# A change to a kernel

A Trainium2 kernel in raw Bass. Each change is traced through the code before it is run; then its result is given, and at the end why.

## The inputs

The reference program's inputs, by name, type and shape:

~~~text
x: float32 [100000, 128]
src: int32 [25000]
dst: int32 [25000]
edge_attr_50: float32 [25000, 50]
edge_weight: float32 [25000]
L0_gnn_W_n2m: float32 [128, 64]
L0_gnn_W_edge: float32 [50, 64]
L0_gnn_W_q: float32 [64, 64]
L0_gnn_b_q: float32 [64]
L0_gnn_W_k: float32 [64, 64]
L0_gnn_b_k: float32 [64]
L0_gnn_W_v: float32 [64, 64]
L0_gnn_b_v: float32 [64]
L0_gnn_W_e: float32 [64, 64]
L0_gnn_W_skip: float32 [64, 64]
L0_gnn_b_skip: float32 [64]
L0_gnn_W_beta: float32 [192, 1]
L0_gnn_W_m2n: float32 [64, 128]
L1_gnn_w1: float32 [128, 128]
L1_gnn_w2: float32 [128, 128]
L1_gnn_b: float32 [128]
~~~

## The kernel

This version passes the check below. Parts that the changes do not touch are left out, as marked.

~~~python
from contextlib import ExitStack
import concourse.bass as bass
from concourse import mybir
F32 = mybir.dt.float32
BF16 = mybir.dt.bfloat16
I32 = mybir.dt.int32
ALU = mybir.AluOpType
ACT = mybir.ActivationFunctionType
AX_X = mybir.AxisListType.X
P = 128
D = 128
DM = 64
R = 50
H = 4
C = DM // H
NJ = 4
GN = NJ * P
U = 4
EPS = 1e-5
TOP = 88.0
FAR = 1e38
NZ = 3
NP = 1
QSCALE = 1.0 / C ** 0.5
def wait(eng, sem, value):
    if not (isinstance(value, int) and value <= 0):
        eng.wait_ge(sem, value)
def live(k, lag, n):
    return not isinstance(k, int) or 0 <= k - lag < n
def back(k, u, it, lag):
    return k - lag, (u - lag) % U, it + (u - lag) // U
def uses(n, slot):
    return -(-(n - slot) // U)
def run_steps(eng, n, lag, step):
    first, whole = max(1, -(-lag // U)), (n - 1) // U
    for k in range(first * U):
        step(k, k % U, k // U)
    with eng.Fori(first, whole) as it:
        for u in range(U):
            step(it * U + u, u, it)
    for k in range(whole * U, n + lag):
        step(k, k % U, k // U)
def gnn_kernel(nc, x, xT, src, dst, ea, eaT, ew, w_n2mT, w_edgeT, w_q, b_q, w_k, b_k, w_v, b_v,
               w_e, w_skip, b_skip, w_beta, w_m2n, w_1, w_2, b_1, out):
    N = x.shape[0]
    E = src.shape[1]
    T = -(-E // (P * U)) * U
    EP = P * T
    G = -(-N // (GN * U)) * U
    assert G == T and G * GN - N < GN and EP - E < T
    VLAST = T - (EP - E)
    T2 = T // 2
    T4 = T // NJ
    G1 = T2 // 2
    GC = G1 + 8
    UV = 12
    h_tab = nc.dram_tensor("h_tab", (N, D), F32, kind="Internal").ap()
    h_two = nc.dram_tensor("h_two", (GC * GN, D), F32, kind="Internal").ap()
    hd_scr = nc.dram_tensor("hd_scr", (T2, P, 2 * D), F32, kind="Internal").ap()
    dst_tab = nc.dram_tensor("dst_s", (EP + 2, 1), I32, kind="Internal").ap()
    ea_s = nc.dram_tensor("ea_s", (EP, R), F32, kind="Internal").ap()
    ea_t = ea_s.rearrange("(p t) r -> p t r", p=P)
    eaT_s = nc.dram_tensor("eaT_s", (T2, R, 2 * P), F32, kind="Internal").ap()
    src_tab = nc.dram_tensor("src_s", (E, 1), I32, kind="Internal").ap()
    ew_tab = nc.dram_tensor("ew_s", (E, 1), F32, kind="Internal").ap()
    dst_s, src_s, ew_s = (tab.rearrange("n a -> a n") for tab in (dst_tab, src_tab, ew_tab))
    with ExitStack() as ctx:
        def sb(name, shape, dt=F32):
            return ctx.enter_context(nc.sbuf_tensor(name, shape, dt))
        def sem(name):
            return ctx.enter_context(nc.semaphore(name))
        pt = ctx.enter_context(nc.psum_tensor("pt", [P, 2, 512], F32))
        pk = ctx.enter_context(nc.psum_tensor("pk", [P, 2, 512], F32))
        pd = ctx.enter_context(nc.psum_tensor("pd", [P, 2, NJ, 256], F32))
# ... lines 75 to 78 left out
        agg = xdT_all
# ... lines 80 to 82 left out
        def scan_part(first, n):
            return scan_buf[:, H * first:H * (first + n)].rearrange("p (h t) -> p h t", h=H)
# ... lines 85 to 91 left out
        psame = pfar
        ones_t = sb("ones_t", [P, T])
        ew_t = sb("ew_t", [P, T])
        gidx = sb("gidx", [P, T, 2], I32)
        sidx = sb("sidx", [P, T], I32)
        ring_a = sb("ring_a", [P, U, D])
        ring_b = sb("ring_b", [P, U, D])
        pair = sb("pair", [P, 2, 2 * D])
        carg = pair[:, 0, 0:D]
        ea_in = sb("ea_in", [P, 1, R])
        q_sb = sb("q_sb", [P, 2, DM])
        prod = sb("prod", [P, 2, DM])
        o3 = sb("o3", [P, 2, 2 * DM])
        xg = sb("xg", [P, U, GN])
        hd_own = sb("hd_own", [P, 2 * D])
        hd2 = [ring_a[:, 0:2, :].rearrange("p a f -> p (a f)"), ring_a[:, 2:4, :].rearrange("p a f -> p (a f)"),
               ring_b[:, 2:4, :].rearrange("p a f -> p (a f)"), hd_own[:, :]]
        stats_b = sb("stats_b", [P, U, 2, 3])
        lv_b = sb("lv_b", [P, U, 2])
        rs_b = sb("rs_b", [P, U, 2])
        nb_b = sb("nb_b", [P, U, 2])
        xgT = scan_buf[:, 0:U * GN].rearrange("p (u n) -> p u n", u=U)
        hpre = sb("hpre", [P, U, GN])
        hpre_b = scan_buf[:, 2 * GN:4 * GN].rearrange("p (u n) -> p u n", u=U)
        hout_own = sb("hout", [P, 2, GN])
        hout = [hout_own[:, 0, :], hout_own[:, 1, :],
                scan_buf[:, U * GN:(U + 1) * GN], scan_buf[:, (U + 1) * GN:(U + 2) * GN]]
        idx2 = sb("idx2", [P, U, 2], I32)
        em = sb("em", [P, 2, NJ])
        ep = sb("ep", [P, 2, NJ])
        beta = sb("beta", [P, 2, NJ])
# ... lines 123 to 126 left out
        def rs_of(ju, i):
            return rs[:, ju, i // 2, i % 2:i % 2 + 1]
        def nb_of(ju, i):
            return nb[:, ju, i // 2, i % 2:i % 2 + 1]
        def mean_of(ju, i):
            return stats[:, ju, i // 2, i % 2, 1:2]
        ident = sb("ident", [P, P])
# ... lines 134 to 137 left out
        r_o = sb("r_o", [P, 2, 2 * D + 1])
# ... lines 139 to 166 left out
        CH = EP // 8
# ... lines 168 to 180 left out
        cumT = hpre[:, 1, 0:P + 1]
        carm = sb("carm", [P, H])
        carn = sb("carn", [P, DM + H])
        S = {n: sem(n) for n in (
            "w_in", "fill_e", "pad_in", "ea_cp", "z_cp", "edge_in", "edge_in2", "padded", "id0", "id1", "fills", "gp_fill", "wprod", "wcopy",
            "rows", "r_o", "rows_in", "dsteps", "issued", "drops", "drop_in", "checked", "ordered",
            "g_all", "g_iota", "g_rank", "ranked", "g_one", "g_ea", "g_out", "g_back", "g_turn",
            "t_a", "xsT_a", "kv_a", "q_a", "v_a", "pr_a", "al_a",
            "mm_d1", "cl_d1", "em_d1", "ep_d1", "be_d1", "pre_d1", "bn_d1", "lv_d1", "rs_d1", "nb_d1", "na_d1",
            "sc", "sc_pe", "sc_act",
            "os_b1", "t_b1", "oT_b1", "mm_b1", "cl_b1", "em_b1", "xb_b1", "ep_b1", "be_b1", "pre_b1", "bn_b1",
            "lv_b1", "rs_b1", "h_b1", "na_b1",
            "h_cp", "agg_b2", "run_b2", "t_d2", "hT_d2", "mm_d2", "u_d2", "bn_d2", "lv_d2", "rs_d2", "out_d2", "na_d2",
            "ag_c", "t_c", "tc_c", "mm_c", "u_c", "bn_c", "lv_c", "rs_c", "z_c")}
        ring = {n: [sem(f"{n}{u}") for u in range(U)] for n in (
            "xs_in", "xd_in", "ea_in", "xg_in", "xgT_in", "h_st",
            "hd_st", "h_sc", "hs_in", "hg_in", "z_st", "hd_in", "z_sc")}
        last = T // U * 16
        n0 = N - GN
        def node0(g):
            return n0 if isinstance(g, int) and g == G - 1 else g * GN
        def rows_of(tab, g):
            b = node0(g)
            if isinstance(b, int):
                return tab[b:b + GN, :].rearrange("(p j) f -> p (j f)", j=NJ)
            return tab[bass.ds(b, GN), :].rearrange("(p j) f -> p (j f)", j=NJ)
        def store_group(eng, tab, st, j, ju):
            if isinstance(j, int) and j == G - 1:
                for q in range(U):
                    eng.wait_ge(ring[st][q], last - (16 if q == ju else 0))
            eng.dma_start(rows_of(tab, j), hout[ju]).then_inc(ring[st][ju], 16)
        val_row = val[:, :, :, :].rearrange("p h c t -> p (h c t)")
        hv_in = [sem(f"hv_in{i}") for i in range(UV)]
        def h_rows(g):
            if g < G1:
                return xg[:, g % U, :]
            i = (g - G1) % UV
            return val_row[:, i * GN:(i + 1) * GN]
        def h_sem(g):
            return ring["hg_in"][g % U] if g < G1 else hv_in[(g - G1) % UV]
        def h_uses(g):
            return 16 * (g // U + 1) if g < G1 else 16 * ((g - G1) // UV + 1)
        def bank_of(g):
            return (g - G1 + 1) % 2 if g >= G1 else 0
        block = ctx.enter_context(nc.Block())
        @block.sync
        def _(sp):
# ... lines 228 to 239 left out
            sp.dma_start(ew_t[0:P - 1, :], ew[0:1, 0:(P - 1) * T].rearrange("a (p t) -> (a p) t", t=T))\
                .then_inc(S["edge_in"], 16)
            sp.dma_start(ew_t[P - 1:P, 0:VLAST], ew[0:1, (P - 1) * T:E]).then_inc(S["edge_in"], 16)
            sp.wait_ge(S["drops"], 1)
            sp.dma_start(drop_row, drop_p).then_inc(S["drop_in"], 16)
            sp.wait_ge(S["rows"], 1)
            for i in range(3):
                sp.dma_start(bias3[i:i + 1, :], brow_b[0:1, i, :]).then_inc(S["rows_in"], 16)
            sp.wait_ge(S["r_o"], 1)
            sp.dma_start(r_o[DM:P, 1, :], r_o[0:DM, 0, :]).then_inc(S["rows_in"], 16)
            sp.wait_ge(S["ea_cp"], 16)
            sp.wait_ge(S["ordered"], 1)
            def step_a(k, u, it):
                if live(k, 0, T):
                    if u % 2 == 0:
                        wait(sp, S["kv_a"], k - 2)
                        sp.dma_start(pair[0:R, u // 2, :], eaT_s[k // 2, :, :] if isinstance(k, int)
                                     else eaT_s[bass.ds(it * 2 + u // 2, 1), :, :].rearrange("a r n -> (a r) n"))\
                            .then_inc(ring["ea_in"][u // 2], 16)
                    wait(sp, S["pre_d1"], k - U + 1)
                    sp.dma_start(xg[:, u, :], rows_of(x, k)).then_inc(ring["xg_in"][u], 16)
                    wait(sp, S["mm_d1"], k - U + 1)
                    sp.dma_start(xgT[:, u, :], xT[k, :, :] if isinstance(k, int)
                                 else xT[bass.ds(k, 1), :, :].rearrange("a p n -> (a p) n"))\
                        .then_inc(ring["xgT_in"][u], 16)
                if live(k, 2 * U, T):
                    j, ju, _ = back(k, u, it, 2 * U)
                    wait(sp, S["na_d1"], j + 1)
                    store_group(sp, h_tab, "h_st", j, ju)
            run_steps(sp, T, 2 * U, step_a)
            for q in range(U):
                sp.wait_ge(ring["h_st"][q], last)
            def load_h(g):
                if U <= g < G1:
                    sp.wait_ge(S["u_d2"], g - U + 1)
                elif g >= G1 + UV:
                    sp.wait_ge(S["u_d2"], g - UV + 1)
                if g == G1:
                    sp.wait_ge(S["os_b1"], T2)
                if g == GC:
                    for q in range(U):
                        sp.wait_ge(ring["h_sc"][q], 32 * uses(T2, q))
                sp.dma_start(h_rows(g), rows_of(h_two if g < GC else h_tab, g)).then_inc(h_sem(g), 16)
            for g in range(GC):
                sp.dma_start(rows_of(h_two, g), rows_of(h_tab, g)).then_inc(S["h_cp"], 16)
            sp.wait_ge(S["h_cp"], 16 * GC)
            sp.wait_ge(S["mm_d1"], G)
# ... lines 287 to 289 left out
            for s in range(T2 + 5):
                j, g = s - 5, s // 2 + 2
                if j >= 0:
                    sp.wait_ge(S["h_b1"], j + 1)
                    sp.wait_ge(S["na_b1"], j + 1)
                    sp.dma_start(hd_scr[j, :, :], hd2[j % U]).then_inc(ring["hd_st"][j % U], 16)
                if s % 2 == 1 and U <= g < G1:
                    load_h(g)
            for g in range(G1, G):
                load_h(g)
            for q in range(U):
                sp.wait_ge(ring["hd_st"][q], 16 * uses(T2, q))
            for q in range(T4):
                u = q % U
                if q >= U:
                    sp.wait_ge(S["u_c"], q - U + 1)
                sp.dma_start(xg[:, u, :].rearrange("p (a n) -> p a n", a=2),
                             hd_scr[2 * q:2 * q + 2, :, :].rearrange("a p n -> p a n"))\
                    .then_inc(ring["hd_in"][u], 16)
            for q in range(U):
                sp.wait_ge(ring["z_st"][q], last)
                sp.wait_ge(ring["z_sc"][q], NJ * 16 * uses(T4, q))
        @block.gpsimd
        def _(gp):
            gp.memset(ident[:, :], 0.0).then_inc(S["id0"], 1)
            gp.wait_ge(S["id0"], 1)
            gp.affine_select(out=ident[:, :], in_=ident[:, :], compare_op=ALU.not_equal, fill=1.0, base=0,
# ... lines 317 to 319 left out
            with gp.If(unsorted > 0):
                gp.wait_ge(S["z_cp"], 16)
                gp.wait_ge(S["ea_cp"], 16)
                gp.dma_start(dst_all.bitcast(I32), dst_s[0:1, 1:EP + 1].to_broadcast([P, EP])).then_inc(S["g_all"], 16)
                gp.iota(jrow.bitcast(I32), [[1, CH]], base=0, channel_multiplier=0).then_inc(S["g_iota"], 1)
                gp.iota(eidx.bitcast(I32), [[1, T]], base=0, channel_multiplier=T).then_inc(S["g_iota"], 1)
                gp.memset(ea_in[:, 0, :], 0.0).then_inc(S["g_one"], 1)
                gp.wait_ge(S["g_one"], 1)
                gp.wait_ge(S["ranked"], 1)
                top_edge, top_place = gp.to_reg(E - 1), gp.to_reg(E)
                def send(t, last_row, seen):
# ... lines 331 to 333 left out
                    if last_row:
                        gp.dma_start(ea_in[P - 1:P, 0, :], ea[bass.ds(t + (P - 1) * T, 1), :]).then_inc(S["g_ea"], 16)
                    gp.tensor_copy(idx2[:, 0, 0:1], col(rank_i)).then_inc(S["g_one"], 1)
                    gp.tensor_copy(idx2[:, 0, 1:2], col(rank1_i)).then_inc(S["g_one"], 1)
                    gp.tensor_copy(one_dst.bitcast(I32), col(d_int[0])).then_inc(S["g_one"], 1)
                    gp.tensor_copy(one_src.bitcast(I32), col(s_int)).then_inc(S["g_one"], 1)
                    gp.tensor_copy(one_ew, col(ew_t)).then_inc(S["g_one"], 1)
                    gp.wait_ge(S["g_one"], 1 + 5 * (t + 1))
                    gp.wait_ge(S["g_ea"], seen + (32 if last_row else 16))
# ... lines 343 to 358 left out
                gp.dma_start(ew_t[0:P - 1, :], ew_s[0:1, 0:(P - 1) * T].rearrange("a (p t) -> (a p) t", t=T))\
                    .then_inc(S["g_back"], 16)
                gp.dma_start(ew_t[P - 1:P, 0:VLAST], ew_s[0:1, (P - 1) * T:E]).then_inc(S["g_back"], 16)
                for i, shift in enumerate((1, 0, 2)):
                    gp.dma_start(d_int[i], dst_s[0:1, shift:shift + EP].rearrange("a (p t) -> (a p) t", t=T))\
                        .then_inc(S["g_back"], 16)
                with gp.Fori(0, T2) as q:
                    for i in range(2):
# ... lines 367 to 369 left out
                        gp.dma_start(eaT_s[bass.ds(q, 1), :, i * P:(i + 1) * P].rearrange("a r p -> p (a r)"),
                                     ea_in[:, 0, :], allow_slow_non_contiguous=True).then_inc(S["g_turn"], 16)
                        gp.wait_ge(S["g_turn"], q * 64 + (32 * i + 32))
                gp.wait_ge(S["g_back"], 7 * 16)
# ... lines 374 to 376 left out
            for k in range(T):
# ... lines 378 to 380 left out
                gp.indirect_dma_start(out=ring_a[:, u, :], out_offset=None, in_=x[:, :],
                                      in_offset=bass.IndirectOffsetOnAxis(ap=gidx[:, k, 0:1], axis=0))\
                    .then_inc(ring["xs_in"][u], 16)
                gp.indirect_dma_start(out=ring_b[:, u, :], out_offset=None, in_=x[:, :],
                                      in_offset=bass.IndirectOffsetOnAxis(ap=gidx[:, k, 1:2], axis=0))\
                    .then_inc(ring["xd_in"][u], 16)
            for q in range(U):
                gp.wait_ge(ring["h_st"][q], last)
            gp.wait_ge(S["h_cp"], 16 * GC)
            for k in range(T2):
                u = k % U
                gp.wait_ge(S["h_b1"], k + 1)
                gp.wait_ge(S["na_b1"], k + 1)
                for i in range(2):
                    gp.indirect_dma_start(out=h_tab[:, :],
                                          out_offset=bass.IndirectOffsetOnAxis(ap=sidx[:, 2 * k + i:2 * k + i + 1], axis=0),
                                          in_=hd2[u][:, i * D:(i + 1) * D], in_offset=None, bounds_check=top_row,
                                          oob_is_err=False).then_inc(ring["h_sc"][u], 16)
            for q in range(U):
                gp.wait_ge(ring["h_sc"][q], 32 * uses(T2, q))
            gp.wait_ge(S["t_a"], T)
            gp.wait_ge(S["mm_b1"], T2)
            for q in range(U):
                gp.wait_ge(ring["hd_st"][q], 16 * uses(T2, q))
            for k in range(T + 3):
                if k < T:
                    u = k % U
                    if k >= U:
                        gp.wait_ge(S["agg_b2"], k - U + 1)
                    gp.indirect_dma_start(out=ring_a[:, u, :], out_offset=None, in_=h_tab[:, :],
                                          in_offset=bass.IndirectOffsetOnAxis(ap=gidx[:, k, 0:1], axis=0))\
                        .then_inc(ring["hs_in"][u], 16)
                j = k - 3
                if j >= 0:
                    gp.wait_ge(ring["hs_in"][j % U], 16 * (j // U + 1))
                    gp.tensor_tensor(agg[:, j, :], ring_a[:, j % U, :], ew_t[:, j:j + 1].to_broadcast([P, D]),
                                     ALU.mult).then_inc(S["agg_b2"], 1)
            for q in range(U):
                gp.wait_ge(ring["z_st"][q], last)
                gp.wait_ge(ring["hs_in"][q], last)
            for k in range(T):
                q, i = k // NJ, k % NJ
                if i == 0:
                    gp.wait_ge(S["z_c"], q + 1)
                gp.indirect_dma_start(out=out[:, :],
                                      out_offset=bass.IndirectOffsetOnAxis(ap=sidx[:, k:k + 1], axis=0),
                                      in_=hout[q % U][:, i * D:(i + 1) * D], in_offset=None, bounds_check=top_row,
                                      oob_is_err=False).then_inc(ring["z_sc"][q % U], 16)
        @block.tensor
        def _(pe):
            pe.wait_ge(S["w_in"], 16 * 16)
            pe.matmul(pk[:, 0, 0:3 * DM], n2mT, kvq_w, start=True, stop=True).then_inc(S["wprod"], 1)
            pe.matmul(pk[0:R, 1, 0:DM], edgeT, e_w, start=True, stop=True).then_inc(S["wprod"], 1)
            pe.matmul(pt[0:DM, 0, 0:P], skip_w, n2mT, start=True, stop=True).then_inc(S["wprod"], 1)
            pe.wait_ge(S["wcopy"], 2)
            pe.matmul(pt[:, 1, 0:D + 1], wnsT, r_c[:, :], start=True, stop=True).then_inc(S["wprod"], 1)
            pe.matmul(pd[0:1, 0, 0, 0:D + 1], bskip, r_c[:, :], start=True, stop=True).then_inc(S["wprod"], 1)
            pe.wait_ge(S["wcopy"], 5)
            pe.wait_ge(S["rows_in"], 4 * 16)
            pe.wait_ge(S["id1"], 1)
            for k in range(T + 1):
                if k > 0:
                    j = k - 1
                    pe.wait_ge(S["xsT_a"], j + 1)
                    pe.wait_ge(ring["ea_in"][j // 2 % 2], 16 * (j // 4 + 1))
                    if j > 1:
                        pe.wait_ge(S["v_a"], j - 1)
# ... lines 448 to 453 left out
                if k < T:
                    u = k % U
                    pe.wait_ge(ring["xs_in"][u], 16 * (k // U + 1))
                    pe.wait_ge(ring["xd_in"][u], 16 * (k // U + 1))
                    if k > 1:
                        pe.wait_ge(S["xsT_a"], k - 1)
                    pe.transpose(pt[:, u % 2, 0:P], ring_b[:, u, :], ident[:, :])
                    pe.transpose(pt[:, u % 2, P:2 * P], ring_a[:, u, :], ident[:, :]).then_inc(S["t_a"], 1)
                    pe.wait_ge(ring["xgT_in"][u], 16 * (k // U + 1))
                    if k > 1:
                        pe.wait_ge(S["pre_d1"], k - 1)
                    for b in range(2):
                        pe.matmul(pd[:, u % 2, 2 * b:2 * b + 2, 0:D + 1], ones3[:, :], bias_x2,
                                  start=True, stop=False)
                        for j in (2 * b, 2 * b + 1):
                            mm = pe.matmul(pd[:, u % 2, j, 0:D + 1], xgT[:, u, j * P:(j + 1) * P], w_sx[:, 0:D + 1],
                                           start=False, stop=j % 2 == 1)
                    mm.then_inc(S["mm_d1"], 1)
            pe.wait_ge(S["sc"], 1)
            pe.transpose(pt[0:H, 0, 0:P], sum_a[:, 0:H], ident[:, :])
            pe.transpose(pt[0:H, 0, P:2 * P], sum_b[:, 0:H], ident[:, :]).then_inc(S["sc_pe"], 1)
            pe.wait_ge(S["sc"], 2)
            pe.transpose(pt[:, 1, 0:H], cumT[0:H, 0:P], ident[0:H, 0:H]).then_inc(S["sc_pe"], 1)
            pe.wait_ge(S["sc"], 4)
            pe.transpose(pt[0:DM + H, 0, 0:P], sum_a[:, 0:DM + H], ident[:, :])
            pe.transpose(pt[0:DM + H, 0, P:2 * P], sum_b[:, 0:DM + H], ident[:, :]).then_inc(S["sc_pe"], 1)
            pe.wait_ge(S["sc"], 5)
            pe.transpose(pt[:, 1, 0:DM + H], cumT[0:DM + H, 0:P], ident[0:DM + H, 0:DM + H]).then_inc(S["sc_pe"], 1)
            pe.wait_ge(S["sc"], 6)
            def b1_turn(k):
                pe.wait_ge(S["os_b1"], k + 1)
                if k > 0:
                    pe.wait_ge(S["oT_b1"], k)
                pe.transpose(pt[:, 1, 0:P], o3[:, k % 2, :], ident[:, :]).then_inc(S["t_b1"], 1)
            def b1_product(j):
                pe.wait_ge(S["oT_b1"], j + 1)
                if j > 1:
                    pe.wait_ge(S["pre_b1"], j - 1)
                for i in range(2):
                    o = pd_bank[:, j % 2, i, 0:2 * D + 1]
                    pe.matmul(o, ones3[:, :], bias3[:, 0:2 * D + 1], start=True, stop=False)
                    pe.matmul(o, xdT_all[:, 2 * j + i, :], w_sx[:, :], start=False, stop=False)
                    mm = pe.matmul(o, ring_b[:, j % 2, :], r_o[:, i, :], start=False, stop=True)
                mm.then_inc(S["mm_b1"], 1)
            def d2_turn(g):
                pe.wait_ge(h_sem(g), h_uses(g))
                if g == G1:
                    pe.wait_ge(S["oT_b1"], T2)
                elif 0 < g <= G1 + 1:
                    pe.wait_ge(S["hT_d2"], g if g < G1 else g - 1)
                elif g > 0:
                    pe.wait_ge(S["hT_d2"], g - 1)
                for i in range(NJ):
                    mm = pe.transpose(pt[:, bank_of(g), i * P:(i + 1) * P], h_rows(g)[:, i * D:(i + 1) * D], ident[:, :])
                mm.then_inc(S["t_d2"], 1)
            def d2_product(g):
                pe.wait_ge(S["hT_d2"], g + 1)
                if g > 1:
                    pe.wait_ge(S["u_d2"], g - 1)
                pe.matmul(pk[:, g % 2, :].rearrange("p (j f) -> p j f", j=NJ), ones3[:, :], bias_z4,
                          start=True, stop=False)
                for i in range(NJ):
                    mm = pe.matmul(pk[:, g % 2, i * D:(i + 1) * D], xgT[:, g % 2, i * P:(i + 1) * P],
                                   w1_sb[:, :], start=False, stop=i == NJ - 1)
                mm.then_inc(S["mm_d2"], 1)
            b1_turn(0)
            for s in range(T2):
                if s + 1 < T2:
                    b1_turn(s + 1)
                b1_product(s)
                if s % 2 == 0:
                    d2_turn(s // 2)
                    if s > 0:
                        d2_product(s // 2 - 1)
            for g in range(G1, G + 1):
                if g < G:
                    d2_turn(g)
                d2_product(g - 1)
            pe.wait_ge(S["u_d2"], G)
            pe.wait_ge(S["sc"], 7)
            pe.transpose(pt[:, 0, 0:P], sum_a, ident[:, :])
            pe.transpose(pt[:, 0, P:2 * P], sum_b, ident[:, :]).then_inc(S["sc_pe"], 1)
            pe.wait_ge(S["sc"], 8)
            pe.transpose(pt[:, 1, 0:D], cumT[:, 0:P], ident[:, :]).then_inc(S["sc_pe"], 1)
            for k in range(T4 + 1):
                if k < T4:
                    u = k % 2
                    pe.wait_ge(ring["hd_in"][k % U], 16 * (k // U + 1))
                    if k > 1:
                        pe.wait_ge(S["tc_c"], k - 1)
# ... lines 544 to 546 left out
                    for i in range(NJ):
                        mm = pe.transpose(pd_bank[:, u, 1, i * P:(i + 1) * P], agg[:, NJ * k + i, :], ident[:, :])
                    mm.then_inc(S["t_c"], 1)
                if k > 0:
                    j = k - 1
# ... lines 552 to 556 left out
                    for i in range(NJ):
                        o = pk[:, j % 2, i * D:(i + 1) * D]
                        pe.matmul(o, xgT[:, j % 2, i * P:(i + 1) * P], w1_sb[:, :], start=False, stop=False)
                        mm = pe.matmul(o, xgT[:, 2 + j % 2, i * P:(i + 1) * P], w2_sb[:, :], start=False,
                                       stop=i == NJ - 1)
                    mm.then_inc(S["mm_c"], 1)
        def inv_std(act, spread, per, log_v, r, mv_sem, lv_sem, rs_sem, j):
            wait(act, mv_sem, j + 1)
            act.activation(log_v, spread, ACT.Ln, bias=eps_c[:, 0:1], scale=per).then_inc(lv_sem, 1)
            wait(act, lv_sem, j + 1)
            act.activation(r, log_v, ACT.Exp, scale=-0.5).then_inc(rs_sem, 1)
        def exp_minus(act, e, logit, cl_sem, em_sem, j):
            act.activation(e, logit, ACT.Relu, bias=top_c[:, 0:1]).then_inc(cl_sem, 1)
            wait(act, cl_sem, j + 1)
            act.activation(e, e, ACT.Exp, bias=top_c[:, 0:1], scale=-1.0).then_inc(em_sem, 1)
        eps_c = sb("eps_c", [P, 1])
        top_c = sb("top_c", [P, 1])
        @block.scalar
        def _(act):
# ... lines 576 to 594 left out
            act.wait_ge(S["wprod"], 3)
            act.activation(wnsT, pt[0:DM, 0, 0:P], ACT.Copy).then_inc(S["wcopy"], 1)
            act.wait_ge(S["wprod"], 4)
            act.activation(w_sx[:, 0:D + 1], pt[:, 1, 0:D + 1], ACT.Copy).then_inc(S["wcopy"], 1)
            act.wait_ge(S["id1"], 1)
            act.activation(w_sx[:, D + 1:2 * D + 1], ident[:, :], ACT.Copy).then_inc(S["wcopy"], 1)
            def scale_rows(ju, n, first=0):
                for i in range(first, n):
                    ins = act.activation(hout[ju][:, i * D:(i + 1) * D], hpre[:, ju, i * D:(i + 1) * D],
                                         ACT.Identity, bias=nb_of(ju, i), scale=rs_of(ju, i))
                return ins
            act.wait_ge(S["z_cp"], 16)
            def step_a(k, u, it):
                if live(k, 1, T):
                    j, ju, _ = back(k, u, it, 1)
                    wait(act, S["kv_a"], j + 1)
                    wait(act, S["pr_a"], j - 1)
                    kv = pk[:, ju % 2, DM:2 * DM].rearrange("p (h c) -> p h c", h=H)
                    vo = val[:, :, :, j] if isinstance(j, int) else \
                        val[:, :, :, bass.ds(j, 1)].rearrange("p h c a -> p h (c a)")
                    act.activation(vo, kv, ACT.Copy).then_inc(S["v_a"], 1)
                    act.activation(q_sb[:, ju % 2, :], pk[:, ju % 2, 2 * DM:3 * DM], ACT.Copy).then_inc(S["q_a"], 1)
                if live(k, 0, T):
                    wait(act, S["t_a"], k + 1)
                    wait(act, S["kv_a"], k)
                    act.activation((xT_two[:, k:k + 2, :] if isinstance(k, int) else xT_two[:, bass.ds(k, 2), :])
                                   .rearrange("p a n -> p (a n)"), pt[:, u % 2, 0:2 * P], ACT.Copy)\
                        .then_inc(S["xsT_a"], 1)
                    wait(act, S["mm_d1"], k + 1)
                    wait(act, S["pre_d1"], k - 1)
                    exp_minus(act, em[:, u % 2, :], pd[:, u % 2, :, D], S["cl_d1"], S["em_d1"], k)
                if live(k, 3, T):
                    g, gu, itg = back(k, u, it, 3)
                    wait(act, S["nb_d1"], g + 1)
                    wait(act, ring["h_st"][gu], 16 * itg)
                    scale_rows(gu, NJ - 1)
                if live(k, 1, T):
                    wait(act, S["bn_d1"], j + 1)
                    act.activation(lv[:, ju, :, :], stats[:, ju, :, :, 2], ACT.Ln, bias=eps_c[:, 0:1], scale=1.0 / D)\
                        .then_inc(S["lv_d1"], 1)
                if live(k, 3, T):
                    scale_rows(gu, NJ, NJ - 1).then_inc(S["na_d1"], 1)
                if live(k, 1, T):
                    wait(act, S["lv_d1"], j + 1)
                    act.activation(rs[:, ju, :, :], lv[:, ju, :, :], ACT.Exp, scale=-0.5).then_inc(S["rs_d1"], 1)
            run_steps(act, T, 3, step_a)
            act.wait_ge(S["sc"], 3)
            act.activation(decay[:, :, :], decay[:, :, :], ACT.Exp).then_inc(S["sc_act"], 1)
            act.activation(alpha[:, :, :], alpha[:, :, :], ACT.Exp).then_inc(S["sc_act"], 1)
            def b1_evict(k):
                act.wait_ge(S["t_b1"], k + 1)
                if k > 1:
                    act.wait_ge(S["mm_b1"], k - 1)
                act.activation(ring_b[:, k % 2, :], pt[:, 1, 0:P], ACT.Copy).then_inc(S["oT_b1"], 1)
            def b1_gate(j):
                act.wait_ge(S["mm_b1"], j + 1)
                if j > 1:
                    act.wait_ge(S["pre_b1"], j - 1)
                exp_minus(act, em[:, j % 2, 0:2], pd_bank[:, j % 2, :, D], S["cl_b1"], S["em_b1"], j)
                act.activation(pair[:, j % 2, :].rearrange("p (i f) -> p i f", i=2),
                               pd_bank[:, j % 2, :, D + 1:2 * D + 1], ACT.Copy).then_inc(S["xb_b1"], 1)
            def b1_rows(j):
                ju = j % U
                act.wait_ge(S["h_b1"], j + 1)
                if j >= U:
                    act.wait_ge(ring["h_sc"][ju], 32 * (j // U))
                    act.wait_ge(ring["hd_st"][ju], 16 * (j // U))
                for i in range(NP):
                    ins = act.activation(hd2[ju][:, i * D:(i + 1) * D], hpre_b[:, ju, i * D:(i + 1) * D],
                                         ACT.Identity, bias=nb_b[:, ju, i:i + 1], scale=rs_b[:, ju, i:i + 1])
                ins.then_inc(S["na_b1"], 1)
            def d2_evict(g):
                act.wait_ge(S["t_d2"], g + 1)
                if g > 1:
                    act.wait_ge(S["mm_d2"], g - 1)
                act.activation(xgT[:, g % 2, :], pt[:, bank_of(g), :], ACT.Copy).then_inc(S["hT_d2"], 1)
            def d2_rows(g):
                act.wait_ge(S["out_d2"], g + 1)
                if g >= U:
                    act.wait_ge(ring["z_st"][g % U], 16 * (g // U))
                scale_rows(g % U, NZ).then_inc(S["na_d2"], 1)
            def d2_store(g):
                act.wait_ge(S["na_d2"], g + 1)
                store_group(act, out, "z_st", g, g % U)
            def d2_spread(g):
                inv_std(act, stats[:, g % U, :, :, 2], 1.0 / D, lv[:, g % U, :, :], rs[:, g % U, :, :],
                        S["bn_d2"], S["lv_d2"], S["rs_d2"], g)
            act.wait_ge(S["sc"], 6)
            b1_evict(0)
            for s in range(T2 + 3):
                if s + 1 < T2:
                    b1_evict(s + 1)
                if s < T2:
                    b1_gate(s)
                if 0 <= s - 3:
                    b1_rows(s - 3)
                if 0 <= s - 1 < T2:
                    j = s - 1
                    inv_std(act, stats_b[:, j % U, :, 2], 1.0 / D, lv_b[:, j % U, :], rs_b[:, j % U, :],
                            S["bn_b1"], S["lv_b1"], S["rs_b1"], j)
                g = s // 2
                if s < T2 and s % 2 == 0:
                    d2_evict(g)
                    if g >= 4:
                        d2_rows(g - 4)
                    if g >= 5:
                        d2_store(g - 5)
                elif s < T2 and g >= 2:
                    d2_spread(g - 2)
            for g in range(G1, G + 5):
# ... lines 705 to 711 left out
            for k in range(T4 + 3):
# ... lines 713 to 716 left out
                if k < T4:
# ... lines 718 to 721 left out
                    act.activation(xgT[:, u, :], pd_bank[:, u, 0, :], ACT.Copy)
                    act.activation(xgT[:, 2 + u, :], pd_bank[:, u, 1, :], ACT.Copy).then_inc(S["tc_c"], 1)
        @block.vector
        def _(dve):
            chain = [0]
            s_ch = sem("chain")
            def link(ins):
                chain[0] += 1
                ins.then_inc(s_ch, 1)
                dve.wait_ge(s_ch, chain[0])
# ... lines 732 to 736 left out
            dve.memset(s_int, 0)
            dve.memset(ew_t[:, :], 0.0).then_inc(S["fill_e"], 1)
            dve.memset(bias3[:, :], 0.0)
            dve.memset(eps_c[:, :], EPS)
# ... lines 741 to 751 left out
            dve.tensor_scalar(r_o[0:DM, 0, 0:D], m2n_w, -1.0, None, ALU.mult)
            dve.tensor_tensor(r_o[0:DM, 0, D:D + 1], beta_w[:, 0:1], beta_w[:, 2:3], ALU.add).then_inc(S["r_o"], 1)
            dve.tensor_tensor(r_c[:, D:D + 1], beta_w[:, 1:2], beta_w[:, 2:3], ALU.subtract).then_inc(S["wcopy"], 1)
            dve.wait_ge(S["drop_in"], 16)
# ... lines 756 to 812 left out
            def pair_stats(ju, pairs):
                for i in range(pairs):
                    two = hpre[:, ju, 2 * i * D:2 * (i + 1) * D].rearrange("p (j f) -> p f j", j=2)
                    ins = dve.bn_stats(stats[:, ju, i, :, :].rearrange("p j s -> p (j s)"), two)
                return ins
            def neg_mean(ju, pairs):
                return dve.scalar_tensor_tensor(out=nb[:, ju, 0:pairs, :], in0=stats[:, ju, 0:pairs, :, 1],
                                                scalar=-1.0, in1=rs[:, ju, 0:pairs, :], op0=ALU.mult, op1=ALU.mult)
            def normalise(to, pieces, ju, n, first=0):
                for i in range(first, n):
                    ins = dve.tensor_scalar(to(i), pieces(i), mean_of(ju, i), rs_of(ju, i),
                                            ALU.subtract, ALU.mult)
                return ins
# ... lines 826 to 926 left out
            dve.tensor_tensor_scan(psame[:, :], same[:, :], ones_t[:, :], 1.0, ALU.mult, ALU.mult)
            def b1_gather_o(k):
                if k > 1:
                    dve.wait_ge(S["t_b1"], k - 1)
                dve.tensor_tensor(o3[:, k % 2, :].rearrange("p (i h c) -> p h c i", i=2, h=H),
                                  val[:, :, :, 2 * k:2 * k + 2],
                                  alpha[:, :, 2 * k:2 * k + 2].rearrange("p h (a i) -> p h a i", a=1)
                                  .to_broadcast([P, H, C, 2]), ALU.mult).then_inc(S["os_b1"], 1)
            def b1_mix(j):
                ju = j % U
                dve.wait_ge(S["em_b1"], j + 1)
                dve.tensor_scalar(ep[:, j % 2, 0:2], em[:, j % 2, 0:2], 1.0, None, ALU.add).then_inc(S["ep_b1"], 1)
                dve.wait_ge(S["ep_b1"], j + 1)
                dve.reciprocal(beta[:, j % 2, 0:2], ep[:, j % 2, 0:2]).then_inc(S["be_b1"], 1)
                dve.wait_ge(S["xb_b1"], j + 1)
                if j >= U:
                    dve.wait_ge(S["h_b1"], j - U + 1)
                    dve.wait_ge(S["na_b1"], j - U + 1)
                dve.wait_ge(S["be_b1"], j + 1)
                for i in range(2):
                    ins = dve.scalar_tensor_tensor(out=hpre_b[:, ju, i * D:(i + 1) * D], in0=pd_bank[:, j % 2, i, 0:D],
                                                   scalar=beta[:, j % 2, i:i + 1],
                                                   in1=pair[:, j % 2, i * D:(i + 1) * D], op0=ALU.mult, op1=ALU.add)
                ins.then_inc(S["pre_b1"], 1)
                dve.wait_ge(S["pre_b1"], j + 1)
                dve.bn_stats(stats_b[:, ju, :, :].rearrange("p j s -> p (j s)"),
                             hpre_b[:, ju, :].rearrange("p (j f) -> p f j", j=2)).then_inc(S["bn_b1"], 1)
            def b1_rows(j):
                ju = j % U
                dve.wait_ge(S["rs_b1"], j + 1)
                dve.scalar_tensor_tensor(out=nb_b[:, ju, :], in0=stats_b[:, ju, :, 1], scalar=-1.0, in1=rs_b[:, ju, :],
                                         op0=ALU.mult, op1=ALU.mult)
                if j >= U:
                    dve.wait_ge(ring["h_sc"][ju], 32 * (j // U))
                    dve.wait_ge(ring["hd_st"][ju], 16 * (j // U))
                for i in range(NP, 2):
                    ins = dve.tensor_scalar(hd2[ju][:, i * D:(i + 1) * D], hpre_b[:, ju, i * D:(i + 1) * D],
                                            stats_b[:, ju, i, 1:2], rs_b[:, ju, i:i + 1], ALU.subtract, ALU.mult)
                ins.then_inc(S["h_b1"], 1)
            def run_sum(t):
                dve.wait_ge(S["agg_b2"], t + 1)
                if t > 1:
                    dve.wait_ge(S["run_b2"], t - 1)
                if t > 0:
                    dve.scalar_tensor_tensor(out=agg[:, t, :], in0=agg[:, t - 1, :], scalar=same[:, t:t + 1],
                                             in1=agg[:, t, :], op0=ALU.mult, op1=ALU.add).then_inc(S["run_b2"], 1)
            def d2_relu(j):
                ju = j % U
                if j >= U:
                    dve.wait_ge(S["out_d2"], j - U + 1)
                    dve.wait_ge(S["na_d2"], j - U + 1)
                dve.wait_ge(S["mm_d2"], j + 1)
                dve.wait_ge(h_sem(j), h_uses(j))
                dve.scalar_tensor_tensor(out=hpre[:, ju, :], in0=pk[:, j % 2, :], scalar=0.0, in1=h_rows(j),
                                         op0=ALU.max, op1=ALU.add).then_inc(S["u_d2"], 1)
            def d2_rows(g):
                gu = g % U
                dve.wait_ge(S["rs_d2"], g + 1)
                neg_mean(gu, NJ // 2)
                if g >= U:
                    dve.wait_ge(ring["z_st"][gu], 16 * (g // U))
                normalise(lambda i: hout[gu][:, i * D:(i + 1) * D],
                          lambda i: hpre[:, gu, i * D:(i + 1) * D], gu, NJ, NZ).then_inc(S["out_d2"], 1)
            def d2_stats(j):
                dve.wait_ge(S["u_d2"], j + 1)
                pair_stats(j % U, NJ // 2).then_inc(S["bn_d2"], 1)
            b1_gather_o(0)
            b1_gather_o(1)
            for s in range(T2 + 2):
                if s + 2 < T2:
                    b1_gather_o(s + 2)
                if 0 <= s - 1 < T2:
                    b1_mix(s - 1)
                if 0 <= s - 2:
                    b1_rows(s - 2)
                g = s // 2
                if s < T2 and s % 2 == 0 and g >= 2:
                    d2_stats(g - 2)
                elif s < T2 and s % 2 == 1:
                    if g >= 1:
                        d2_relu(g - 1)
                    if g >= 3:
                        d2_rows(g - 3)
            d2_stats(G1 - 2)
            done = 0
            for g in range(G1, G + 3):
# ... lines 1013 to 1026 left out
            dve.tensor_copy(sum_a, agg[:, T - 1, :])
            dve.tensor_copy(sum_b, psame[:, T - 1:T].to_broadcast([P, D])).then_inc(S["sc"], 1)
            dve.wait_ge(S["sc_pe"], 5)
            dve.memset(cumT[:, 0:1], 0.0)
# ... lines 1031 to 1035 left out
            for k in range(T4 + 3):
# ... lines 1037 to 1043 left out
                if 0 <= j < T4:
                    dve.wait_ge(S["mm_c"], j + 1)
                    dve.wait_ge(ring["hd_in"][j % U], 16 * (j // U + 1))
                    if j >= U:
                        dve.wait_ge(S["z_c"], j - U + 1)
                    dve.scalar_tensor_tensor(out=hpre[:, j % U, :], in0=pk[:, j % 2, :], scalar=0.0,
                                             in1=xg[:, j % U, :], op0=ALU.max, op1=ALU.add).then_inc(S["u_c"], 1)
                if g >= 0:
                    dve.wait_ge(S["rs_c"], g + 1)
                    if g < U:
                        dve.wait_ge(ring["z_st"][g], last)
                    else:
                        dve.wait_ge(ring["z_sc"][g % U], NJ * 16 * (g // U))
                    normalise(lambda i: hout[g % U][:, i * D:(i + 1) * D],
                              lambda i: hpre[:, g % U, i * D:(i + 1) * D], g % U, NJ).then_inc(S["z_c"], 1)
# ... lines 1059 to 1061 left out
_OUT = ((100000, 128), "float32")
def kernel(**inputs):
# ... lines 1064 to 1089 left out
    args = {k: nc.dram_tensor(f"in_{k}", v.shape, _mybir.dt.from_np(v.dtype), kind="ExternalInput").ap()
            for k, v in arrays.items()}
    out = nc.dram_tensor("out_z", _OUT[0], _mybir.dt.from_np(_np.dtype(_OUT[1])), kind="ExternalOutput").ap()
# ... lines 1093 to 1096 left out
~~~

## The check

Each version is built for the chip and then run in the instruction-level simulator with its race detector on. The run must end, and the outputs must be finite and agree with the reference within bounds. A version can fail by a data race, a semaphore race, a deadlock, NaN or inf, wrong values, a read of memory that it has not written, or a refusal by the build. The simulator fills memory that was never written with NaN and refuses most reads of bytes that still belong to an earlier tile. The race detector takes semaphore waits and drains, with what follows from them, as order. Queue order serves between TensorE's matmuls and transposes, except in the row-tile case below; on another engine it does not order a compute instruction's write after an earlier compute instruction's read, whatever the distance. It also counts as data races, when nothing orders them, two engines on one PSUM bank and 32-partition quadrant, reads included; two matmuls from different row tiles of one tiling mode into one bank and quadrant; and two Pool instructions in which different Q7 cores both read or both write the same 16 partitions, the cores being counted from each operand's start partition. A wait on an engine's compute instruction covers its earlier compute instructions. Most reads of SBUF or PSUM bytes last written under another tensor's name are refused, padding included.

## Change 1, to the kernel above

~~~diff
--- before.py
+++ after.py
@@ -104,6 +104,8 @@
         o3 = sb("o3", [P, 2, 2 * DM])
         xg = sb("xg", [P, U, GN])
         hd_own = sb("hd_own", [P, 2 * D])
+        oT_own = sb("oT_own", [P, P])
+        oT = [ring_b[:, 0, :], ring_b[:, 1, :], oT_own[:, :]]
         hd2 = [ring_a[:, 0:2, :].rearrange("p a f -> p (a f)"), ring_a[:, 2:4, :].rearrange("p a f -> p (a f)"),
                ring_b[:, 2:4, :].rearrange("p a f -> p (a f)"), hd_own[:, :]]
         stats_b = sb("stats_b", [P, U, 2, 3])
@@ -193,9 +195,13 @@
             "h_cp", "agg_b2", "run_b2", "t_d2", "hT_d2", "mm_d2", "u_d2", "bn_d2", "lv_d2", "rs_d2", "out_d2", "na_d2",
             "ag_c", "t_c", "tc_c", "mm_c", "u_c", "bn_c", "lv_c", "rs_c", "z_c")}
         ring = {n: [sem(f"{n}{u}") for u in range(U)] for n in (
-            "xs_in", "xd_in", "ea_in", "xg_in", "xgT_in", "h_st",
-            "hd_st", "h_sc", "hs_in", "hg_in", "z_st", "hd_in", "z_sc")}
+            "xs_in", "xd_in", "xg_in", "xgT_in", "h_st",
+            "hd_st", "h_sc", "hg_in", "z_st", "hd_in", "z_sc")}
         last = T // U * 16
+        ring["ea_in"] = [sem(f"ea_in{i}") for i in range(2)]
+        UG = U + 2
+        GL = U
+        hs_in = [sem(f"hs_in{i}") for i in range(UG)]
         n0 = N - GN
         def node0(g):
             return n0 if isinstance(g, int) and g == G - 1 else g * GN
@@ -262,11 +268,7 @@
                     sp.dma_start(xgT[:, u, :], xT[k, :, :] if isinstance(k, int)
                                  else xT[bass.ds(k, 1), :, :].rearrange("a p n -> (a p) n"))\
                         .then_inc(ring["xgT_in"][u], 16)
-                if live(k, 2 * U, T):
-                    j, ju, _ = back(k, u, it, 2 * U)
-                    wait(sp, S["na_d1"], j + 1)
-                    store_group(sp, h_tab, "h_st", j, ju)
-            run_steps(sp, T, 2 * U, step_a)
+            run_steps(sp, T, 0, step_a)
             for q in range(U):
                 sp.wait_ge(ring["h_st"][q], last)
             def load_h(g):
@@ -402,22 +404,20 @@
             gp.wait_ge(S["mm_b1"], T2)
             for q in range(U):
                 gp.wait_ge(ring["hd_st"][q], 16 * uses(T2, q))
-            for k in range(T + 3):
+            for k in range(T + GL):
                 if k < T:
-                    u = k % U
-                    if k >= U:
-                        gp.wait_ge(S["agg_b2"], k - U + 1)
-                    gp.indirect_dma_start(out=ring_a[:, u, :], out_offset=None, in_=h_tab[:, :],
+                    if k >= UG:
+                        gp.wait_ge(S["agg_b2"], k - UG + 1)
+                    gp.indirect_dma_start(out=agg[:, k, :], out_offset=None, in_=h_tab[:, :],
                                           in_offset=bass.IndirectOffsetOnAxis(ap=gidx[:, k, 0:1], axis=0))\
-                        .then_inc(ring["hs_in"][u], 16)
-                j = k - 3
+                        .then_inc(hs_in[k % UG], 16)
+                j = k - GL
                 if j >= 0:
-                    gp.wait_ge(ring["hs_in"][j % U], 16 * (j // U + 1))
-                    gp.tensor_tensor(agg[:, j, :], ring_a[:, j % U, :], ew_t[:, j:j + 1].to_broadcast([P, D]),
+                    gp.wait_ge(hs_in[j % UG], 16 * (j // UG + 1))
+                    gp.tensor_tensor(agg[:, j, :], agg[:, j, :], ew_t[:, j:j + 1].to_broadcast([P, D]),
                                      ALU.mult).then_inc(S["agg_b2"], 1)
             for q in range(U):
                 gp.wait_ge(ring["z_st"][q], last)
-                gp.wait_ge(ring["hs_in"][q], last)
             for k in range(T):
                 q, i = k // NJ, k % NJ
                 if i == 0:
@@ -482,9 +482,9 @@
             pe.wait_ge(S["sc"], 6)
             def b1_turn(k):
                 pe.wait_ge(S["os_b1"], k + 1)
-                if k > 0:
-                    pe.wait_ge(S["oT_b1"], k)
-                pe.transpose(pt[:, 1, 0:P], o3[:, k % 2, :], ident[:, :]).then_inc(S["t_b1"], 1)
+                if k > 1:
+                    pe.wait_ge(S["oT_b1"], k - 1)
+                pe.transpose(pt[:, 1, k % 2 * P:(k % 2 + 1) * P], o3[:, k % 2, :], ident[:, :]).then_inc(S["t_b1"], 1)
             def b1_product(j):
                 pe.wait_ge(S["oT_b1"], j + 1)
                 if j > 1:
@@ -493,7 +493,7 @@
                     o = pd_bank[:, j % 2, i, 0:2 * D + 1]
                     pe.matmul(o, ones3[:, :], bias3[:, 0:2 * D + 1], start=True, stop=False)
                     pe.matmul(o, xdT_all[:, 2 * j + i, :], w_sx[:, :], start=False, stop=False)
-                    mm = pe.matmul(o, ring_b[:, j % 2, :], r_o[:, i, :], start=False, stop=True)
+                    mm = pe.matmul(o, oT[j % 3], r_o[:, i, :], start=False, stop=True)
                 mm.then_inc(S["mm_b1"], 1)
             def d2_turn(g):
                 pe.wait_ge(h_sem(g), h_uses(g))
@@ -517,9 +517,10 @@
                                    w1_sb[:, :], start=False, stop=i == NJ - 1)
                 mm.then_inc(S["mm_d2"], 1)
             b1_turn(0)
+            b1_turn(1)
             for s in range(T2):
-                if s + 1 < T2:
-                    b1_turn(s + 1)
+                if s + 2 < T2:
+                    b1_turn(s + 2)
                 b1_product(s)
                 if s % 2 == 0:
                     d2_turn(s // 2)
@@ -637,15 +638,19 @@
                 if live(k, 1, T):
                     wait(act, S["lv_d1"], j + 1)
                     act.activation(rs[:, ju, :, :], lv[:, ju, :, :], ACT.Exp, scale=-0.5).then_inc(S["rs_d1"], 1)
-            run_steps(act, T, 3, step_a)
+                if live(k, 4, T):
+                    g, gu, _ = back(k, u, it, 4)
+                    wait(act, S["na_d1"], g + 1)
+                    store_group(act, h_tab, "h_st", g, gu)
+            run_steps(act, T, 4, step_a)
             act.wait_ge(S["sc"], 3)
             act.activation(decay[:, :, :], decay[:, :, :], ACT.Exp).then_inc(S["sc_act"], 1)
             act.activation(alpha[:, :, :], alpha[:, :, :], ACT.Exp).then_inc(S["sc_act"], 1)
             def b1_evict(k):
                 act.wait_ge(S["t_b1"], k + 1)
-                if k > 1:
-                    act.wait_ge(S["mm_b1"], k - 1)
-                act.activation(ring_b[:, k % 2, :], pt[:, 1, 0:P], ACT.Copy).then_inc(S["oT_b1"], 1)
+                if k > 2:
+                    act.wait_ge(S["mm_b1"], k - 2)
+                act.activation(oT[k % 3], pt[:, 1, k % 2 * P:(k % 2 + 1) * P], ACT.Copy).then_inc(S["oT_b1"], 1)
             def b1_gate(j):
                 act.wait_ge(S["mm_b1"], j + 1)
                 if j > 1:
@@ -681,11 +686,12 @@
                         S["bn_d2"], S["lv_d2"], S["rs_d2"], g)
             act.wait_ge(S["sc"], 6)
             b1_evict(0)
+            b1_evict(1)
             for s in range(T2 + 3):
-                if s + 1 < T2:
-                    b1_evict(s + 1)
                 if s < T2:
                     b1_gate(s)
+                if s + 2 < T2:
+                    b1_evict(s + 2)
                 if 0 <= s - 3:
                     b1_rows(s - 3)
                 if 0 <= s - 1 < T2:
@@ -990,11 +996,11 @@
             def d2_stats(j):
                 dve.wait_ge(S["u_d2"], j + 1)
                 pair_stats(j % U, NJ // 2).then_inc(S["bn_d2"], 1)
-            b1_gather_o(0)
-            b1_gather_o(1)
+            for s in range(3):
+                b1_gather_o(s)
             for s in range(T2 + 2):
-                if s + 2 < T2:
-                    b1_gather_o(s + 2)
+                if s + 3 < T2:
+                    b1_gather_o(s + 3)
                 if 0 <= s - 1 < T2:
                     b1_mix(s - 1)
                 if 0 <= s - 2:
~~~

### Trace

1. The hunks, in order.
 - Allocation: new `oT_own` [P, P], and a list `oT` of three slots (ring_b[:,0], ring_b[:,1], oT_own).
 - Semaphores: `ea_in` becomes a list of 2, `hs_in` a list of `UG` = 6, with `GL` = 4.
 - SP `step_a`: the h_tab store goes away, and lag becomes 0.
 - Pool: the gather lands in `agg[:, k, :]` and is multiplied in place; the final `hs_in` waits go.
 - PE `b1_turn`: alternates columns 0:128 and 128:256 of `pt[:, 1]`, with wait `oT_b1` >= k-1.
 - PE `b1_product`: reads `oT[j % 3]`.
 - PE loop: turns run two ahead.
 - ACT `step_a`: stores h_tab at lag 4.
 - ACT `b1_evict`: reads the alternating column halves, waits `mm_b1` >= k-2 and writes `oT[k % 3]`.
 - ACT loop: two evicts come first, then gate(s) before evict(s+2).
 - DVE: `b1_gather_o` runs three ahead.

2. `oT` slots. `b1_evict(k)` is the first writer of `oT_own` (k=2), and `b1_product(2)` reads it after `oT_b1` >= 3. Reuse: evict(3) rewrites ring_b[:,0] after `mm_b1` >= 1, that is after product(0). Generally, evict(k) waits for product(k-3), the last reader of the slot. `hd2[2]` uses ring_b[:, 2:4], so it does not meet slots 0 and 1. The earlier xd gathers into ring_b end before PE's `t_a` transposes, and phase b1 starts behind `sc` >= 6. The new tensor costs 512 bytes per partition; the growth is small.

3. `ea_in` with two semaphores. SP increments `ring["ea_in"][u // 2]` only at u = 0 and 2, so indices are 0 and 1. PE waits on `[j // 2 % 2]`, also 0 and 1. The two removed semaphores were never used, so this closes.

4. SP with lag 0, ACT with lag 4. N = 100000 and GN = 512 give G = T = 196. For SP, `first` = 1 and `whole` = 48, so the static head is k = 0..3, the loop 1..47, the tail 192..195. For ACT the tail is 192..199. At k=4 in the loop, `back(k, u, it, 4)` gives group 0, slot 0; at k=199 it gives the static integer 195, which takes the `j == G - 1` branch. There ACT waits for the other slots at 784 and its own at 768; stores 192, 193 and 194 were issued at k=196..198, and slot 3's earlier 48 uses total 768. No self-wait follows.

5. Overwriting hout on ACT. `scale_rows(gu, NJ - 1)` for g waits `ring["h_st"][gu]` >= 16*itg, the store of g-4, which was issued at step g. The rows for g run at step g+3, later in the program. The store itself waits `na_d1` >= g+1, and that increment is on the last row piece of the same engine, so it covers the earlier pieces. Closed.

6. Pool gather. Could it overwrite live `xdT_all`? The loop is behind `gp.wait_ge(S["mm_b1"], T2)`, so all 98 products that read it are complete. Slots agg[:, k] are each gathered once. At k=6 the reuse of hs_in[0] waits `agg_b2` >= 1; multiply 0 was issued at k=4 after `hs_in[0]` >= 16. At the end, k=195 waits for `agg_b2` >= 190, and multiply 189 ran at trip 193. No two DMAs share a semaphore in flight, and the multiply is in place on the same partitions. DVE `run_sum(t)` waits `agg_b2` >= t+1 before touching agg[:, t]. The dropped tail waits on hs_in are covered, because each multiply waited for its gather.

7. Do the b1 turns and evicts deadlock? PE: turn(0), turn(1), then turn(2) needs `oT_b1` >= 1, from evict(0). product(0) needs `oT_b1` >= 1. ACT: evict(0), evict(1), gate(0) needing `mm_b1` >= 1, then evict(2) needing `t_b1` >= 3. Turn(2) and product(0) precede those on PE without needing evict(2). DVE's gather_o(2) needs `t_b1` >= 1, given by turn(0); gather_o(3) at s=0 needs `t_b1` >= 2. At a middle s=40, turn(42) needs `oT_b1` >= 41, from evict(40), issued after gate(38); product(40) needs the same. At s=97 no turn remains, and product(97) needs `oT_b1` >= 98 from evict(97), issued at ACT step 95. It progresses.

8. Now the PSUM bank of the transposes. turn(k) writes `pt[:, 1, k % 2 * P:(k % 2 + 1) * P]`. The tensor is `[P, 2, 512]` F32, so index 1 is one whole 2 KiB bank; both halves, columns 0:128 and 128:256, lie in it, on all 128 partitions. Question: can ACT read one half while PE writes the other?
 evict(0) waits `t_b1` >= 1, met by turn(0), and reads columns 0:128. turn(1) waits only `os_b1` >= 2, since `if k > 1:` skips its `oT_b1` wait, and writes columns 128:256. `os_b1` comes from DVE's gather_o(0) and gather_o(1), neither of which waits for ACT's evict. Both engines passed `sc` >= 6 before. No semaphore leads from evict(0) to turn(1), and evict(0) does not wait for `t_b1` >= 2. So they are unordered.

9. Does the steady state order them? turn(42) at s=40 waits `oT_b1` >= 41, which is evict(40). evict(41) reads bank 1 after `t_b1` >= 42, met by turn(41). Another PE wait before turn(42): product(39) with `oT_b1` >= 40. Through `os_b1` >= 43: gather_o(42) runs on DVE at s=39, after mix(37), whose `xb_b1` comes from ACT gate(37), before evict(41). So evict(41) and turn(42) are unordered too. The removed line `pe.wait_ge(S["oT_b1"], k)` was what held them apart.

10. Is that a fault when columns are disjoint? The Trainium skill's PSUM page states that two engines on the same bank and quadrant collide even at disjoint columns, and that guarding must be by bank × quadrant. The check counts this as a data race as well. Other bank 1 users: d2_turn uses `bank_of(g)` = 0 for g < G1, and g = G1 gives bank 1 behind `oT_b1` >= T2, so those stay clear.

11. Weighing: steps 2 to 7 close, and no space or operand refusal shows. Step 8's pair, PE turn(1) against ACT evict(0) in bank 1 of `pt`, has no order on any schedule and repeats through all 98 steps. The forecast is a data race reported as a PSUM bank conflict at the start of phase b1.

Verdict before the run: it fails with a data race (chance of passing: 4 in 100).

### Result

The version failed with a data race.

~~~text
PsumBankConflict: PSUM bank conflict (core 0): Activation READ(pt) and the earlier PE WRITE(pt) both use PSUM bank 1, partitions 0-31, and nothing orders them: the earlier instruction is PE instruction #2169 and engine Activation is only synchronized with PE instructions through #2168.
Prior Instruction I-8394 :  PE Matmult wait:S[os_b1]>=2 out=[dt.float32@pt_set+640:[[1024, 128], [1, 128]]] in=[dt.float32@ident_set:[[128, 128], [1, 128]], dt.float32@o3_set+128:[[256, 128], [1, 128]]] start_tensor_calc=True stop_tensor_calc=True is_transpose=True tile_size=(128, 128) tile_position=(0, 0)  update:S[t_b1]++1
Current Instruction I-13511 : ACT Activation wait:S[t_b1]>=1 out=[dt.float32@ring_b_set:[[512, 128], [1, 128]]] in=[dt.float32@pt_set+512:[[1024, 128], [1, 128]], 0, 1, 0] func=ActivationFunctionType.Copy  update:S[oT_b1]++1
~~~

## Trying a fix

Steps 8 and 9 found this fault. The earlier instruction is turn(1), `pt_set+640`, after `os_b1` >= 2; the current one is evict(0), `pt_set+512`, after `t_b1` >= 1. Both use bank 1. With `pt`, `pk` and `pd` filling eight banks, a repair must make turn(k) wait for evict(k-1).

~~~diff
--- before.py
+++ after.py
@@ -483,6 +483,6 @@
             def b1_turn(k):
                 pe.wait_ge(S["os_b1"], k + 1)
-                if k > 1:
-                    pe.wait_ge(S["oT_b1"], k - 1)
+                if k > 0:
+                    pe.wait_ge(S["oT_b1"], k)
                 pe.transpose(pt[:, 1, k % 2 * P:(k % 2 + 1) * P], o3[:, k % 2, :], ident[:, :]).then_inc(S["t_b1"], 1)
             def b1_product(j):
~~~

evict(k) follows turn(k) by `t_b1`, and turn(k+1) now follows evict(k), so bank 1 has one user at a time. The new risk is a deadlock. turn(s+2) needs evict(s+1), which ACT issues after gate(s-1), and that needs only product(s-1), earlier on PE; turn(2) needs evict(1), ahead of gate(0). The three `oT` slots and the in-place gather stay. A fault later in the run, behind left-out lines, is the remaining doubt. Chance of passing: 88 in 100.

The patched version passed the check.

The patched version passed in the simulator and was not run on a chip. The patch cures the fault and gives up turn k overlapping evict k-1; the alternating columns stay.

"a repair must make turn(k) wait for evict(k-1)" is too strong: evict(k) could instead wait for turn(k+1), up to the last turn, with the changed turn wait kept; that is untried. "needs only product(s-1)" is false: once s > 2, gate(s-1) also waits for `pre_b1` >= s-2.

## Why change 1 failed

The deciding rule is in the check and on the Trainium skill's PSUM page: two engines need an order by bank and quadrant, and the column does not matter. In the first kernel `pe.wait_ge(S["oT_b1"], k)` gave that order.

A chip would give wrong results if the two overlap: the page reports `PSUM_COLLISION` for a TensorE write against a ScalarE read, with readers mostly getting wrong data.

The trace in hindsight. Steps 8 and 10 decided it and hold.

Step 11 is false in "repeats through all 98 steps": evict(k) meets turn(k+1) for k = 0 to 96, so there are 97 such pairs, evict(97) having no later turn.

The failing run stopped at this conflict. The patched version passed with the three-slot `oT`, the in-place multiply on `agg` and the h_tab store on ACT left in place, so the closings in steps 2 to 6 stand in the simulator.

To carry over. When a PSUM double buffer is made from two column ranges and the wait on the reader is loosened by one turn, check whether both ranges share a 2 KiB bank and quadrant; if they do, each write and the other engine's read of the neighbouring range still need an order.
